# A change to a kernel

A Trainium2 kernel in raw Bass. Each change is traced through the code before it is run; then its result is given, and at the end why.

## The inputs

From the reference program:

~~~python
kernel_name = 'mk_macaron_d1_jaxref_r8_f296b4'
~~~

The reference program's inputs, by name, type and shape:

~~~text
L0_attn_x: float32 [4, 512, 128]
L0_attn_wq: float32 [128, 16, 64]
L0_attn_bq: float32 [16, 64]
L0_attn_wk: float32 [128, 16, 64]
L0_attn_bk: float32 [16, 64]
L0_attn_wv: float32 [128, 16, 64]
L0_attn_bv: float32 [16, 64]
L0_attn_wo: float32 [16, 64, 128]
L0_attn_bo: float32 [128]
L0_ffn_gate_w: float32 [128, 8]
L0_ffn_gate_b: float32 [8]
L0_ffn_w1: float32 [8, 128, 512]
L0_ffn_b1: float32 [8, 512]
L0_ffn_w2: float32 [8, 512, 128]
L0_ffn_b2: float32 [8, 128]
L0_ffn_ln_g: float32 [128]
L0_ffn_ln_b: float32 [128]
~~~

## The kernel

This version passes the check below. Parts that the changes do not touch are left out, as marked.

~~~python
from contextlib import ExitStack
import concourse.bass as bass
from concourse import mybir
ALU = mybir.AluOpType
ACT = mybir.ActivationFunctionType
F32 = mybir.dt.float32
F32R = mybir.dt.float32r
# ... lines 8 to 13 stand in the diff
BT = ST * P
BANK = 512
E = 8
HC = 4
HP = 8
NB = 4
# ... lines 20 to 28 left out
FFN1, ATT, FFN2 = 0, 1, 2
DENSE = {FFN1: 0, FFN2: 3}
SPARSE = {FFN1: (1, 2, 3), FFN2: (0, 1, 2)}
GROUPS = {FFN1: ((0,), (1, 2, 3)), FFN2: ((0,), (1,), (2,), (3,))}
JT = 12
BW = 256
DYN = 11
KB = E + DYN
CAP = JT * P
ROWS1 = KB * BW
ROWS2 = E * CAP + DYN * BW
# ... lines 40 to 46 left out
U_END1 = 2 * E + KB
# ... lines 48 to 101 left out
def timeline():
# ... lines 103 to 167 left out
    between = {s + 1: [("oT", NB - 1)],
               s + 3: [("stats", FFN2, 3)], s + 4: [("norm", FFN2, 3)], s + 5: [("xT", FFN2, 3, "C")],
               s + 6: [("gate", FFN2, 3, "C")], s + 7: tops(FFN2, 3)[:2], s + 8: tops(FFN2, 3)[2:] + [("exp", FFN2, 3)],
# ... lines 171 to 173 left out
               d + 6: [("comb", FFN2, 0), ("fstat", FFN2, 0)], d + 8: [("finish", FFN2, 0), *gathers(FFN2, 2), ("store", 0)],
               d + 9: [("comb", FFN2, 1), ("fstat", FFN2, 1)], d + 10: [("finish", FFN2, 1), ("store", 1)],
               d + 12: [("comb", FFN2, 2), ("fstat", FFN2, 2)], d + 14: [("finish", FFN2, 2), ("store", 2)]}
    run(s, U_LAST + 1, between, s + 2)
# ... lines 178 to 184 stand in the diff
    at = {st: i for i, st in enumerate(steps)}
    assert len(at) == len(steps)
    place, ring_use, uses, kinds = {}, {}, {"A": 0, "C": 0, "D": 0}, {}
    feature_use = {}
    for st in steps:
        k = st[0]
        place[st] = kinds.get(k, 0)
        kinds[k] = place[st] + 1
        ring = st[-1] if st[-1] in ("A", "C", "D") else ("A" if k in ("up", "K", "Q", "G", "z", "oT") else None)
# ... lines 194 to 200 left out
    for st in steps:
# ... lines 202 to 208 left out
    with ctx:
        def sb(name, shape, dt=F32, scope=ctx):
            return scope.enter_context(nc.sbuf_tensor(name, shape, dt))
        def sem(name):
            return ctx.enter_context(nc.semaphore(name))
        x = sb("x", [P, TILES, P])
        W = sb("W", [P, E, 2, 2, BANK], F32R)
        Ah = sb("Ah", [P, 2, 2 * BANK], F32R)
        Al = sb("Al", [P, 2, 2 * BANK], F32R)
        VW = sb("VW", [P, HP, 2 * P])
# ... lines 219 to 225 stand in the diff
        xh = sb("xh", [P, 2, BT], F32R)
        xl = sb("xl", [P, 2, BT], F32R)
        tok = sb("tok", [P, JT, P])
# ... lines 229 to 236 stand in the diff
        before = sb("before", [P, P], BF16)
        every = sb("every", [P, P], BF16)
        gain = sb("gain", [P, P])
        shift = sb("shift", [P, P])
# ... lines 241 to 247 stand in the diff
        gw = sb("gw", [P, E])
        gb = sb("gb", [P, E])
# ... lines 250 to 261 left out
        two = sb("two", [P, JT])
# ... lines 263 to 267 left out
        gL = sb("gL", [P, JT, E])
# ... lines 269 to 278 left out
        dy = sb("dy", [P, 2, JT], I32)
        nblk = sb("nblk", [P, E])
        thr = gX[:, 0:OVER, :].rearrange("p q e -> p (q e)").rearrange("p (e q) -> p e q", q=OVER)
        cum = sb("cum", [P, E])
        adj = sb("adj", [P, E])
        le = sb("le", [P, DYN, E])
        cuts = le[:, 0:E, :]
        ek = sb("ek", [P, DYN])
        bef = sb("bef", [P, DYN])
        val = sb("val", [P, DYN])
        tab = sb("tab", [P, 2, 2, 16], I32)
        probs = sb("probs", [P, E, ST])
# ... lines 291 to 315 left out
        km = sb("km", [P, 2, 2 * BANK])
        qm = sb("qm", [P, HP, BANK])
        oT = sb("oT", [P, BANK])
        zr = oT[:, 0:P]
        kxT = sb("kxT", [P, HP, P])
        Gs = sb("Gs", [P, HP, P])
        kt = sb("kt", [P, HP, P])
        zhl = sb("zhl", [P, 2, P], F32R)
        psA = ctx.enter_context(nc.psum_tensor("psA", [P, 2, 2 * BANK], F32))
        psB = ctx.enter_context(nc.psum_tensor("psB", [P, 2, BANK], F32))
        psC = ctx.enter_context(nc.psum_tensor("psC", [P, 2, BANK], F32))
        table = nc.dram_tensor("gate_table", [2, E * ST, P], F32, kind="Internal").ap()
        xs = [nc.dram_tensor("sorted1", [ROWS1, P], F32, kind="Internal").ap(),
              nc.dram_tensor("sorted2", [ROWS2, P], F32, kind="Internal").ap()]
        ys = [nc.dram_tensor("results1", [ROWS1, P], F32, kind="Internal").ap(),
              nc.dram_tensor("results2", [ROWS1, P], F32, kind="Internal").ap()]
        def ps(st):
            ring, n = ring_use[st]
            return psA[:, n % 2, :] if ring == "A" else psC[:, 1 if ring == "C" else 0, :]
        ksum_ps = psC[:, 0, BANK // 2:BANK // 2 + HP]
# ... lines 336 to 353 left out
        scattered = [sem("scattered1"), sem("scattered2")]
# ... lines 355 to 360 left out
        ident_ready = sem("ident_ready")
        route_consts = sem("route_consts")
        consts_ready = sem("consts_ready")
# ... lines 364 to 366 left out
        cols_ready = sem("cols_ready")
# ... lines 368 to 376 left out
        xh_ready = sem("xh_ready")
        xl_ready = sem("xl_ready")
        xg_ready = sem("xg_ready")
        logits_read = sem("logits_read")
# ... lines 381 to 396 left out
        down_done = sem("down_done")
# ... lines 398 to 401 left out
        x_final = sem("x_final")
        X_ready = sem("X_ready")
        feature_ready = sem("feature_ready")
        wo2_zero = sem("wo2_zero")
        prep_ready = sem("prep_ready")
# ... lines 407 to 411 left out
        ksum_full = sem("ksum_full")
        kt_added = sem("kt_added")
# ... lines 414 to 420 stand in the diff
        oT_ready = sem("oT_ready")
        dve_chain = sem("dve_chain")
# ... lines 423 to 433 left out
        def probs2_count(r, n):
            gi = next(i for i, ns in enumerate(GROUPS[r]) if n in ns)
            return place[("soft", r, gi)] + 1
        def is_dense(r, n):
            return r != ATT and DENSE[r] == n
        def ix(r):
            return 0 if r == FFN1 else 1
        def nth_of(st, kind_test):
            return sum(kind_test(s2) for s2 in steps[:at[st]])
        xl_count = {st: nth_of(st, lambda s2: s2[0] == "xT" and (s2[1] == ATT or is_dense(*s2[1:3]))) + 1
                    for st in steps if st[0] == "xT"}
        xg_count = {st: nth_of(st, lambda s2: s2[0] == "xT" and s2[1] != ATT) + 1 for st in steps if st[0] == "xT"}
        group_no, count = {}, 0
        for u, (r, kind, a, p) in enumerate(UNITS):
# ... lines 448 to 460 left out
        def y_tile(r, n, t):
            if is_dense(r, n):
                return ps(accT_step(r))[:, t * P:(t + 1) * P]
# ... lines 464 to 469 stand in the diff
            ring, n = ring_use[st]
            eng.wait_ge(full[ring], n + 1)
        def wait_left(eng, st):
            kind = st[0]
            if kind == "bias":
                eng.wait_ge(cols_ready, 1)
            elif kind == "xT":
                if st[1] != ATT:
                    eng.wait_ge(xg_ready, xg_count[st])
                if st[1] == ATT or is_dense(*st[1:3]):
                    eng.wait_ge(xl_ready, xl_count[st])
            elif kind == "gate":
                eng.wait_ge(logits_read, place[st] + 1)
# ... lines 483 to 549 left out
        def _(sp):
# ... lines 551 to 553 left out
            expert, row = {}, {}
            def load_xb(u):
                r, _, k, o = UNITS[u]
                s = sparse_no(u)
                if o == 0:
                    sp.wait_ge(scattered[ix(r)], 16 * 2 * JT)
                    if r == FFN2:
                        sp.wait_ge(feature_ready, len(feature_use))
                if o >= 4:
                    sp.wait_ge(xbT_full, s - 3)
                src = rows_of(r, k)
                sp.dma_start(xb[:, s % 4, :].rearrange("p (a d) -> p a d", a=2), src.rearrange("(a p) d -> p a d", p=P))\
                    .then_inc(xb_loaded[s % 4], 16)
            def rows_of(r, k):
                if r == FFN1:
# ... lines 569 to 575 stand in the diff
                if i in (0, DYN):
                    if r == FFN1:
                        wait_full(sp, ("VW", 3, "C"))
                    else:
# ... lines 580 to 591 stand in the diff
                i = dyn_no(u)
                if i == 0:
                    wait_full(sp, accT_step(FFN1))
                if i == DYN:
                    sp.wait_ge(out_done, NB * HP // 2)
# ... lines 597 to 603 stand in the diff
            sp.dma_start(x[:, ST:TILES, :], x_v[:, ST:TILES, :]).then_inc(x_loaded[1], 16)
            sp.dma_start(gw[:, :], gate_w).then_inc(small_loaded, 16)
            sp.dma_start(gb[:, :], gate_b.partition_broadcast(P)).then_inc(small_loaded, 16)
            for st in steps:
# ... lines 608 to 644 left out
                elif kind == "pb":
                    r, = a
                    if r == FFN2:
                        sp.wait_ge(down_done, U_DENSE[FFN2] - 1)
                    for e in range(2):
                        sp.wait_ge(table_stored, 16 * (place[st] + 1))
                        src = table[place[st], e * ST:(e + 1) * ST, :].rearrange("t p -> (t p)")
                        sp.dma_start(pb[:, e, :], src.partition_broadcast(P)).then_inc(pb_loaded[e], 16)
                elif kind == "mix" and UNITS[a[0]][2] < E - 2:
# ... lines 654 to 656 left out
                    src = table[ix(r), (e + 2) * ST:(e + 3) * ST, :].rearrange("t p -> (t p)")
                    sp.dma_start(pb[:, e % 2, :], src.partition_broadcast(P)).then_inc(pb_loaded[e % 2], 16)
                elif kind == "xb":
                    u, = a
# ... lines 661 to 677 stand in the diff
                    if unit == "s":
                        if o + 4 < KB:
                            load_xb(u + 4)
                        if k >= E and k - E + 2 < DYN:
# ... lines 682 to 701 left out
        def _(pe):
# ... lines 703 to 717 left out
            for st in steps:
# ... lines 719 to 740 left out
                elif kind == "route":
# ... lines 742 to 745 left out
                    T = s.stop - s.start
# ... lines 747 to 811 left out
                elif kind == "down":
# ... lines 813 to 820 left out
                    if unit == "d":
                        if p == 0:
                            wait_bank(gno)
                        for q in range(2):
                            c = 2 * p + q
                            cs = slice(c * P, (c + 1) * P)
                            hs = slice(q * BANK, (q + 1) * BANK)
                            last = split3(psB[:, gno % 2, :], W[:, k, 1, 0, cs], W[:, k, 1, 1, cs], hh[:, u % HS, hs], hl[:, u % HS, hs],
                                          c == 0, c == HC - 1)
                    else:
# ... lines 831 to 834 left out
                        for c in range(HC):
# ... lines 836 to 838 left out
                            hs = slice(c * BW, (c + 1) * BW)
# ... lines 840 to 851 left out
                elif kind == "accT":
                    r, ring = a
                    pe.wait_ge(acc_ready, place[st] + 1)
                    for t in range(ST):
                        last = nc.tensor.transpose(ps(st)[:, t * P:(t + 1) * P], acc[:, t * P:(t + 1) * P], ident[:, :])
                    last.then_inc(full[ring], 1)
                elif kind == "bvwo":
                    hf = a[0]
                    pe.wait_ge(prep_ready, 1)
                    pe.wait_ge(wo_loaded, 32)
                    for q in range(4):
                        c = 4 * hf + q
                        for j in range(2):
                            last = nc.tensor.matmul(ps(st)[:, q * P:(q + 1) * P], kt0[:, c, :], wo2[:, c, j * P:(j + 1) * P],
# ... lines 866 to 925 left out
                elif kind == "G":
                    n, = a
                    pe.wait_ge(kxT_ready, n + 1)
                    for h in range(2 * HP):
                        c, j = divmod(h, 2)
                        hs = slice(64 * j, 64 * j + 64)
# ... lines 932 to 934 left out
                elif kind == "den":
                    n, hf = a
                    pe.wait_ge(ksum_ready, n + 1)
                    pe.wait_ge(feature_ready, feature_use[("Q", n, 3)] + 1)
                    for c in range(4 * hf, 4 * hf + 4):
                        for q in range(4):
                            last = nc.tensor.matmul(den_ps[32 * q:32 * (q + 1), :], ksum[:, 32 * c:32 * (c + 1)],
                                                    qm[:, c, P * q:P * (q + 1)], start=(c == 0), stop=(c == HP - 1))
                    if hf == 1:
# ... lines 944 to 953 stand in the diff
                    pe.wait_ge(qz_ready, HP // 2 * n + j + 1)
                    pe.wait_ge(G_ready, n + 1)
# ... lines 956 to 969 left out
        def _(act):
# ... lines 971 to 979 left out
            for st in steps:
                kind, a = st[0], st[1:]
                if kind == "W0":
                    act.wait_ge((w1_loaded, w2_loaded)[a[0]], 16)
                    nc.scalar.copy(W[:, 0, a[0], 0, :], stage[:, 0, a[0], :]).then_inc(hi_split, 1)
                elif kind == "W" and 0 < a[0] < WU:
# ... lines 986 to 988 left out
                    nc.scalar.copy(dst, stage[:, u % 2, :, :]).then_inc(hi_split, 1)
                elif kind == "fill1":
                    act.wait_ge(zero_ready, 1)
                    act.dma_start(xs[0].rearrange("(p r) d -> p (r d)", p=P).rearrange("p (a n) -> p a n", a=8),
                                  Z.unsqueeze(1).to_broadcast([P, 8, ROWS1 // 8])).then_inc(filled[0], 16)
                elif kind == "bias":
                    wait_full(act, st)
                    nc.scalar.copy(cols[:, :], ps(st)[:, 0:57]).then_inc(cols_ready, 1)
# ... lines 997 to 1003 stand in the diff
                    for t in range(ST):
                        act.wait_ge(g_loaded[v][t], 32 * (c // 2 + 1))
                        nc.scalar.activation(g[:, v, 2 * t, :], g[:, v, 2 * t, :], ACT.Copy,
                                             scale=pr[:, ix(r), 0, off(r, n) + t:off(r, n) + t + 1]).then_inc(top1_scaled, 1)
                elif kind == "norm" and norm_by_act(*a):
# ... lines 1009 to 1018 left out
                    elif n == 3:
                        act.wait_ge(kv_done, ST * NB)
# ... lines 1021 to 1025 left out
                elif kind == "xT":
                    r, n, ring = a
                    wait_full(act, st)
                    if r == ATT or is_dense(r, n):
                        if r == ATT and n == 1:
                            wait_full(act, ("up", 2 * E - 1))
                        elif r == ATT and n >= 2:
                            wait_full(act, ("Q", n - 2, 3))
                            wait_full(act, ("K", n - 2, 3))
                        elif r == FFN2:
                            wait_full(act, ("Q", 2, 3))
                        nc.scalar.copy(xh[:, xslot(r, n), :], ps(st)[:, 0:BT]).then_inc(xh_ready, 1)
                    if r != ATT:
                        earlier = [s2 for s2 in steps[:at[st]] if s2[0] == "gate"]
                        if earlier:
                            wait_full(act, earlier[-1])
                        nc.scalar.copy(xg[:, :], ps(st)[:, 0:BT]).then_inc(xg_ready, 1)
                elif kind == "xb":
                    u, = a
                    s = sparse_no(u)
                    act.wait_ge(xbT_full, s + 1)
                    if s == KB:
                        act.wait_ge(feature_ready, len(feature_use))
                    if s % KB >= 2:
                        wait_full(act, ("up", u - 2))
                    nc.scalar.copy(xbh[:, s % 2, :], psC[:, 0, (s % 2) * BW:(s % 2 + 1) * BW]).then_inc(xbh_ready, 1)
                elif kind == "up":
                    u, = a
                    r, unit, k, p = UNITS[u]
                    if u == 0:
                        act.wait_ge(cols_ready, 1)
                    if u == U_SPARSE[FFN2]:
                        act.wait_ge(kv_done, NB * ST)
# ... lines 1059 to 1120 left out
                elif kind == "kvout":
                    n, = a
                    act.wait_ge(kv_done, ST * (n + 1))
                    if n == 0:
                        act.wait_ge(down_done, U_END1)
# ... lines 1126 to 1129 left out
                elif kind == "ksum":
                    n, = a
                    act.wait_ge(ksum_full, n + 1)
                    if n > 0:
                        act.wait_ge(den_full, n)
                        act.wait_ge(bias_ready, n)
# ... lines 1136 to 1142 stand in the diff
                    act.wait_ge(ksum_ready, n + 1)
                    if n > 0:
                        act.wait_ge(out_done, HP // 2 * n)
                    else:
                        act.wait_ge(down_done, U_END1)
# ... lines 1148 to 1163 stand in the diff
                    if n > 0:
                        wait_full(act, ("oT", n - 1))
                    nc.scalar.activation(oT[:, :], psC[:, 1, :], ACT.Identity, bias=cols[:, 56:57]).then_inc(oT_ready, 1)
        @block.vector
        def _(dve):
            link_count = [0]
            def link(ins):
                link_count[0] += 1
                ins.then_inc(dve_chain, 1)
                dve.wait_ge(dve_chain, link_count[0])
# ... lines 1174 to 1184 left out
            def bc(v, s):
                return v.unsqueeze(2).to_broadcast([P, s.stop - s.start, E])
            def rank_of(s):
                return order[:, :].unsqueeze(1).to_broadcast([P, s.stop - s.start, E])
# ... lines 1189 to 1195 stand in the diff
                    nc.vector.memset(tok[:, :, :].rearrange("p t d -> p (t d)")[:, 0:ROWS2 // 16], 0.0).then_inc(zero_ready, 1)
                elif kind == "stats":
# ... lines 1198 to 1208 left out
                elif kind == "W0":
                    dve.wait_ge(hi_split, a[0] + 1)
                    nc.vector.tensor_tensor(W[:, 0, a[0], 1, :], stage[:, 0, a[0], :], W[:, 0, a[0], 0, :].bitcast(F32),
                                            ALU.subtract).then_inc(w_ready if a[0] else w1_ready, 1)
                elif kind == "Wl":
                    u, = a
                    dve.wait_ge(hi_split, u + 2)
                    s = stage[:, u % 2, :, :]
# ... lines 1217 to 1243 stand in the diff
                        link(nc.vector.tensor_tensor(gA[:, s, :], gA[:, s, :], rank_of(s), ALU.mult))
                        link(nc.vector.tensor_reduce(gm2[:, s], gA[:, s, :], AX_X, ALU.max))
                    elif i == 1:
# ... lines 1247 to 1249 left out
                        nc.vector.tensor_tensor(ex[:, ix(r), full_s], gm2[:, s], gm1[:, s], ALU.subtract).then_inc(logits_ready, 1)
# ... lines 1251 to 1258 left out
                elif kind == "soft":
                    r, gi = a
# ... lines 1261 to 1273 left out
                elif kind == "route":
                    r, gi, ring = a
# ... lines 1276 to 1305 left out
                elif kind in ("slots", "dest"):
                    r = a[0]
                    s = tiles_of(r, a[1]) if kind == "slots" else slice(0, JT)
                    T = s.stop - s.start
# ... lines 1310 to 1394 left out
                    batch_stats(stats_of[("finish", r, n)], lambda t: y_tile(r, n, t))
                elif kind == "finish":
                    r, n = a
                    s = stats_of[st]
                    def tmp(t):
                        if is_dense(r, n):
                            return xg[:, t * P:(t + 1) * P]
                        return g[:, place[("comb", r, n)] % 2, 2 * t + 1, :]
                    dve.wait_ge(stats_ready, s + 1)
                    dve.wait_ge(ln_loaded, 32)
                    dve.wait_ge(route_consts, 2)
                    for t in range(ST):
                        last = nc.vector.scalar_tensor_tensor(tmp(t), y_tile(r, n, t), mv[:, s % 4, t, 0:1], gain[:, :], ALU.subtract, ALU.mult)
                    link(last)
                    dve.wait_ge(rstd_ready, s + 1)
                    dve.wait_ge(x_shifted, place[("shift", r, n)] + 1)
# ... lines 1411 to 1413 left out
                    last.then_inc(x_final, 1)
                elif kind == "shift":
# ... lines 1416 to 1418 left out
                    xb_ = x[:, ST * n:ST * (n + 1), :]
# ... lines 1420 to 1426 left out
                elif kind in ("Kf", "Qf"):
# ... lines 1428 to 1430 left out
                    if kind == "Kf":
                        ti = ST * n + i
                        if ti >= 2:
                            dve.wait_ge(kv_done, ti - 1)
                            dve.wait_ge(kt_added, adds_of(ti - 2))
                        dst = km[:, ti % 2, :]
                    else:
                        if n == 0:
                            dve.wait_ge(down_done, U_END1)
                        else:
                            dve.wait_ge(out_done, HP // 2 * (n - 1) + i + 1)
                        dst = qm[:, 2 * i:2 * i + 2, :].rearrange("p c n -> p (c n)")
                    linear = ps(("K", n, i)) if kind == "Kf" else R[:, fslot(k), :]
# ... lines 1444 to 1454 stand in the diff
                    nc.vector.tensor_scalar(zr, den_ps, ATT_EPS, None, ALU.add).then_inc(den_read, 1)
# ... lines 1456 to 1472 stand in the diff
            link_count = [0]
            def link(ins):
                link_count[0] += 1
                ins.then_inc(pool_chain, 1)
                pool.wait_ge(pool_chain, link_count[0])
            link(nc.gpsimd.memset(ident[:, :], 0.0))
            nc.gpsimd.affine_select(out=ident[:, :], in_=ident[:, :], compare_op=ALU.not_equal, fill=1.0, base=0,
                                    pattern=[[-1, P]], channel_multiplier=1)
            nc.gpsimd.memset(less1[:, :], -1.0)
            link(nc.gpsimd.memset(half[:, :], -0.5))
            pool.engine_nop().then_inc(ident_ready, 1)
            def route_constants():
# ... lines 1485 to 1497 left out
                nc.gpsimd.affine_select(out=tri[:, :, :], in_=tri[:, :, :], compare_op=ALU.is_ge, fill=0.0, base=0,
                                        pattern=[[1, E], [-1, E]], channel_multiplier=0)
                link(nc.gpsimd.affine_select(out=before[:, :], in_=every[:, :], compare_op=ALU.is_gt, fill=0.0, base=0,
                                             pattern=[[1, P]], channel_multiplier=-1))
                pool.engine_nop().then_inc(route_consts, 1)
            for st in steps:
# ... lines 1504 to 1525 left out
                elif kind == "scatter":
                    r, j = a
                    gi = next(i for i, _ in enumerate(GROUPS[r]) if tiles_of(r, i).start <= j < tiles_of(r, i).stop)
# ... lines 1529 to 1533 left out
                elif kind == "gather":
# ... lines 1535 to 1542 left out
                    else:
                        prior = next(s2 for s2 in steps if s2[0] == "comb" and place[s2] == c - 2)
                        pool.wait_ge(x_final, place[("finish", *prior[1:])] + 1)
# ... lines 1546 to 1551 left out
                elif kind == "consts":
                    nc.gpsimd.memset(wo2, 0.0).then_inc(wo2_zero, 1)
                    wait_full(pool, xT_step(FFN1, 0))
                    pool.wait_ge(ln_loaded, 32)
# ... lines 1556 to 1573 stand in the diff
                    pool.wait_ge(cols_ready, 1)
                    link(nc.gpsimd.memset(kt0[:, :, :], 0.0))
                    for hs in (slice(0, 64), slice(64, P)):
                        link(nc.gpsimd.tensor_copy(kt0[hs, :, hs], cols[hs, 48:56].unsqueeze(2).to_broadcast([64, HP, 64])))
# ... lines 1578 to 1584 stand in the diff
                    for row in (0, 32):
                        r1 = slice(row, row + 1)
                        link(nc.gpsimd.tensor_scalar(bk_rows[r1, :], bk_rows[r1, :], 1.0, 1.0, ALU.add, ALU.mult))
# ... lines 1588 to 1605 stand in the diff
_OUTS = [((4, 512, 128), 'float32')]
def kernel(**inputs):
# ... lines 1608 to 1613 left out
    for name in _INS:
        a = _np.ascontiguousarray(inputs[name])
        arrays[f"in_{name}_dram"] = a
        args.append(nc.dram_tensor(f"in_{name}_dram", a.shape, _mybir.dt.from_np(a.dtype), kind="ExternalInput").ap())
    for i, (shape, dtype) in enumerate(_OUTS):
        dt = _mybir.dt.from_np(_np.dtype(dtype))
        args.append(nc.dram_tensor(f"out_{i}_dram", shape, dt, kind="ExternalOutput").ap())
# ... lines 1621 to 1624 left out
~~~

## The check

Each version is built for the chip and then run in the instruction-level simulator with its race detector on. The run must end, and the outputs must be finite and agree with the reference within bounds. A version can fail by a data race, a semaphore race, a deadlock, NaN or inf, wrong values, a read of memory that it has not written, or a refusal by the build. The simulator fills memory that was never written with NaN and refuses most reads of bytes that still belong to an earlier tile. The race detector takes semaphore waits and drains, with what follows from them, as order. Queue order serves between TensorE's matmuls and transposes, except in the row-tile case below; on another engine it does not order a compute instruction's write after an earlier compute instruction's read, whatever the distance. It also counts as data races, when nothing orders them, two engines on one PSUM bank and 32-partition quadrant, reads included; two matmuls from different row tiles of one tiling mode into one bank and quadrant; and two Pool instructions in which different Q7 cores both read or both write the same 16 partitions, the cores being counted from each operand's start partition. A wait on an engine's compute instruction covers its earlier compute instructions. Most reads of SBUF or PSUM bytes last written under another tensor's name are refused, padding included.

## Change 1, to the kernel above

~~~diff
--- before.py
+++ after.py
@@ -8,6 +8,7 @@
 BF16 = mybir.dt.bfloat16
 I32 = mybir.dt.int32
 AX_X = mybir.AxisListType.X
+AX_XY = mybir.AxisListType.XY
 P = 128
 TILES = 16
 ST = 4
@@ -178,7 +179,31 @@
     down(U_LAST - 1)
     down(U_LAST)
     t += [("accT", FFN2, "C"), ("fstat", FFN2, 3), ("finish", FFN2, 3), ("store", 3)]
-    return t
+    return split(t)
+def split(t):
+    out = []
+    for st in t:
+        kind, a = st[0], st[1:]
+        if kind == "comb":
+            out.append(("top1", *a))
+        if kind == "denz":
+            if a[1] == 0:
+                out.append(("denz", a[0]))
+            continue
+        out.append(st)
+        if kind == "z":
+            out.append(("qz", *a))
+        elif kind == "xT":
+            out.append(("xl", *a[:2]))
+        elif kind == "oT":
+            out.append(("att", *a))
+        elif kind == "gate":
+            out.append(("logits", *a[:2]))
+        elif kind == "Kf" and a[1] > 0:
+            out.append(("kt", *a))
+        elif kind == "consts":
+            out.append(("picks",))
+    return out
 def kernel_body(nc: bass.Bass, x_in, wq, bq, wk, bk, wv, bv, wo, bo, gate_w, gate_b,
                         w1, b1, w2, b2, ln_g, ln_b, out):
     steps = timeline()
@@ -219,7 +244,7 @@
         loading = ExitStack()
         stage = sb("stage", [P, 2, 2, BANK], scope=loading)
         loading.close()
-        bkr = sb("bkr", [48, 2 * BANK], F32R)
+        bkr = sb("bkr", [P, 2 * BANK], F32R)
         bvwo = sb("bvwo", [P, HP, P])
         xn = sb("xn", [P, 2, ST, P])
         kt0 = xn[:, :, :, :].rearrange("p a t m -> p (a t) m")
@@ -229,8 +254,9 @@
         xg = sb("xg", [P, BT])
         g = sb("g", [P, 2, 2 * ST, P])
         wo2 = g[:, :, :, :].rearrange("p a t m -> p (a t m)").rearrange("p (c m) -> p c m", c=HP)
-        pick = sb("pick", [48, HP, P], F32R)
-        z2 = sb("z2", [48, BANK], F32R)
+        pick = sb("pick", [P, HP, P], F32R)
+        head = sb("head", [P, 2 * HP])
+        lower = sb("lower", [P, 1])
         ksum = sb("ksum", [P, HP * 32])
         kcol = sb("kcol", [P, HP])
         ident = sb("ident", [P, P])
@@ -241,7 +267,7 @@
         loading = ExitStack()
         rows = sb("rows", [57, P], scope=loading)
         loading.close()
-        ones2 = sb("ones2", [48, P], F32R)
+        ones2 = sb("ones2", [P, P], F32R)
         cols = sb("cols", [P, 57])
         cols_e = sb("cols_e", [P, E, HC + 1])
         cols_d = sb("cols_d", [P, 4, HC + 1])
@@ -414,7 +440,7 @@
         G_ready = sem("G_ready")
         den_full = sem("den_full")
         den_read = sem("den_read")
-        z_split = sem("z_split")
+        pick_ready = sem("pick_ready")
         z_ready = sem("z_ready")
         qz_ready = sem("qz_ready")
         out_done = sem("out_done")
@@ -464,6 +490,8 @@
             return g[:, place[("comb", r, n)] % 2, 2 * t, :]
         def xT_step(r, n):
             return next(st for st in steps if st[0] == "xT" and st[1:3] == (r, n))
+        def gate_step(r, n):
+            return next(st for st in steps if st[0] == "gate" and st[1:3] == (r, n))
         def accT_step(r):
             return next(st for st in steps if st[0] == "accT" and st[1] == r)
         def wait_full(eng, st):
@@ -569,7 +597,13 @@
                     return xs[0][k * BW:(k + 1) * BW, :]
                 if k < E:
                     return xs[1][k * CAP:k * CAP + BW, :]
-                return xs[1][bass.ds(row[k - E], BW), :]
+                if k not in row:
+                    row[k] = sp.value_load(tab[0:1, 1, 1, k - E:k - E + 1], min_val=0, max_val=ROWS2 - BW)
+                return xs[1][bass.ds(row[k], BW), :]
+            def expert_of(r, k):
+                if (r, k) not in expert:
+                    expert[r, k] = sp.value_load(tab[0:1, ix(r), 0, k - E:k - E + 1], min_val=0, max_val=E - 1)
+                return expert[r, k]
             def load_wd1(u):
                 r, _, k, _ = UNITS[u]
                 i = dyn_no(u)
@@ -580,12 +614,12 @@
                         sp.wait_ge(feature_ready, len(feature_use))
                 if i % DYN >= 2:
                     wait_full(sp, ("up", over_unit[i - 2]))
-                src = W[:, bass.ds(expert[r, k - E], 1), 0, :, :].rearrange("p e a n -> p (e a n)")
+                src = W[:, bass.ds(expert_of(r, k), 1), 0, :, :].rearrange("p e a n -> p (e a n)")
                 sp.dma_start(Wd1[:, i % 2, :, :].rearrange("p a n -> p (a n)").bitcast(F32), src.bitcast(F32))\
                     .then_inc(wd1_loaded[i % 2], 16)
                 if i >= 4:
                     sp.wait_ge(b_free, group_no[over_unit[i - 4]] + 1)
-                csrc = cols_e[:, bass.ds(expert[r, k - E], 1), :].rearrange("p e c -> p (e c)")
+                csrc = cols_e[:, bass.ds(expert_of(r, k), 1), :].rearrange("p e c -> p (e c)")
                 sp.dma_start(cols_d[:, i % 4, :], csrc).then_inc(cold_loaded[i % 4], 16)
             def load_wd2(u):
                 r, _, k, _ = UNITS[u]
@@ -597,7 +631,7 @@
                     sp.wait_ge(ksum_full, NB)
                 if i % DYN >= 2:
                     sp.wait_ge(down_done, over_unit[i - 2] + 1)
-                src = W[:, bass.ds(expert[r, k - E], 1), 1, :, :].rearrange("p e a n -> p (e a n)")
+                src = W[:, bass.ds(expert_of(r, k), 1), 1, :, :].rearrange("p e a n -> p (e a n)")
                 sp.dma_start(Wd2[:, i % 2, :, :].rearrange("p a n -> p (a n)").bitcast(F32), src.bitcast(F32))\
                     .then_inc(wd2_loaded[i % 2], 16)
             sp.dma_start(x[:, 0:ST, :], x_v[:, 0:ST, :]).then_inc(x_loaded[0], 16)
@@ -661,17 +695,15 @@
                     r, _, k, o = UNITS[u]
                     if o == 0:
                         first = [v for v in over_unit if UNITS[v][0] == r][:2]
+                        load_xb(u)
                         sp.wait_ge(tab_ready, ix(r) + 1)
-                        for i in range(DYN):
-                            expert[r, i] = sp.value_load(tab[0:1, ix(r), 0, i:i + 1], min_val=0, max_val=E - 1)
-                            if r == FFN2:
-                                row[i] = sp.value_load(tab[0:1, 1, 1, i:i + 1], min_val=0, max_val=ROWS2 - BW)
-                        for v in first:
-                            load_wd1(v)
-                        for v in range(u, u + 4):
-                            load_xb(v)
-                        for v in first:
-                            load_wd2(v)
+                        load_wd1(first[0])
+                        load_xb(u + 1)
+                        load_wd1(first[1])
+                        load_xb(u + 2)
+                        load_xb(u + 3)
+                        load_wd2(first[0])
+                        load_wd2(first[1])
                 elif kind == "up":
                     u, = a
                     r, unit, k, o = UNITS[u]
@@ -944,10 +976,14 @@
                         last.then_inc(den_full, 1)
                 elif kind == "z":
                     n, j = a
+                    pe.wait_ge(pick_ready, 1)
                     pe.wait_ge(z_ready, n + 1)
                     for q in range(2):
                         c = 2 * j + q
-                        last = nc.tensor.matmul(ps(st)[:, q * BANK:(q + 1) * BANK], pick[:, c, :], z2[:, :], start=True, stop=True)
+                        for t in range(ST):
+                            rows_t = slice(32 * t, 32 * (t + 1))
+                            last = nc.tensor.matmul(ps(st)[:, q * BANK + t * P:q * BANK + (t + 1) * P], pick[rows_t, c, :], zhl[rows_t, 1, :],
+                                                    start=True, stop=True)
                     last.then_inc(full["A"], 1)
                 elif kind == "out":
                     n, j = a
@@ -997,7 +1033,7 @@
                     act.wait_ge(cols_ready, 1)
                     nc.scalar.copy(cols_e[:, :, 0:HC], cols[:, 0:E * HC].rearrange("p (e c) -> p e c", c=HC))
                     nc.scalar.copy(cols_e[:, :, HC:HC + 1], cols[:, 32:40].unsqueeze(2)).then_inc(cols_e_ready, 1)
-                elif kind == "comb":
+                elif kind == "top1":
                     r, n = a
                     c, v = place[st], place[st] % 2
                     act.wait_ge(probs2_ready, probs2_count(r, n))
@@ -1136,7 +1172,8 @@
                     nc.scalar.copy(kcol[:, :], ksum_ps)
                     for j in range(2):
                         hs = slice(64 * j, 64 * j + 64)
-                        last = nc.scalar.copy(ksum[hs, j:j + 34 * HP - 33:34], ksum_ps[hs, :])
+                        for d in (0, 16):
+                            last = nc.scalar.copy(ksum[hs, d + j:d + j + 34 * HP - 33:34], ksum_ps[hs, :])
                     last.then_inc(ksum_ready, 1)
                 elif kind == "gs":
                     n, = a
@@ -1148,16 +1185,6 @@
                     for c in range(HP):
                         last = nc.scalar.activation(Gs[:, c, :], bvwo[:, c, :], ACT.Copy, scale=kcol[:, c:c + 1])
                     last.then_inc(bias_ready, 1)
-                elif kind == "denz" and a[1] == 1:
-                    n = a[0]
-                    act.wait_ge(z_split, n + 1)
-                    if n > 0:
-                        wait_full(act, ("z", n - 1, 3))
-                    for q in range(4):
-                        for k in range(2):
-                            last = nc.scalar.copy(z2[32 * k:32 * k + 16, q * P:(q + 1) * P],
-                                                  zhl[32 * q:32 * q + 16, k, :].bitcast(F32))
-                    last.then_inc(z_ready, 1)
                 elif kind == "outc":
                     n, = a
                     act.wait_ge(out_done, HP // 2 * (n + 1))
@@ -1189,7 +1216,6 @@
             for st in steps:
                 kind, a = st[0], st[1:]
                 if kind == "W" and a[0] == 0:
-                    nc.vector.memset(z2[:, :].bitcast(F32), 0.0)
                     nc.vector.memset(Z, 0.0).then_inc(zero_ready, 1)
                 elif kind == "fill":
                     dve.wait_ge(scattered[0], 16 * 2 * JT)
@@ -1217,27 +1243,28 @@
                     h, l = (W[:, u, :, 0, :], W[:, u, :, 1, :]) if u < E else (
                         Ah[:, u - E, :].rearrange("p (a n) -> p a n", a=2), Al[:, u - E, :].rearrange("p (a n) -> p a n", a=2))
                     nc.vector.tensor_tensor(l, s, h.bitcast(F32), ALU.subtract).then_inc(w_ready, 1)
-                elif kind == "xT":
-                    r, n, ring = a
+                elif kind == "xl":
+                    r, n = a
                     if r == ATT or is_dense(r, n):
+                        src = xT_step(r, n)
                         v = xslot(r, n)
-                        dve.wait_ge(xh_ready, xl_count[st])
+                        dve.wait_ge(xh_ready, xl_count[src])
                         if r != ATT:
-                            dve.wait_ge(xg_ready, xg_count[st])
-                        nc.vector.tensor_tensor(xl[:, v, :], ps(st)[:, 0:BT], xh[:, v, :].bitcast(F32), ALU.subtract).then_inc(xl_ready, 1)
-                elif kind == "gate":
-                    r, n, ring = a
-                    wait_full(dve, st)
+                            dve.wait_ge(xg_ready, xg_count[src])
+                        nc.vector.tensor_tensor(xl[:, v, :], ps(src)[:, 0:BT], xh[:, v, :].bitcast(F32), ALU.subtract).then_inc(xl_ready, 1)
+                elif kind == "logits":
+                    r, n = a
+                    wait_full(dve, gate_step(r, n))
                     dve.wait_ge(small_loaded, 32)
                     j = off(r, n) % JT
-                    nc.vector.tensor_tensor(gL[:, j:j + ST, :], ps(st)[:, 0:ST * E].rearrange("p (t e) -> p t e", e=E),
+                    nc.vector.tensor_tensor(gL[:, j:j + ST, :], ps(gate_step(r, n))[:, 0:ST * E].rearrange("p (t e) -> p t e", e=E),
                                             gb[:, :].unsqueeze(1).to_broadcast([P, ST, E]), ALU.add).then_inc(logits_read, 1)
                 elif kind == "top":
                     r, gi, i = a
                     full_s = tiles_of(r, gi)
                     s = slice(full_s.start % JT, full_s.start % JT + full_s.stop - full_s.start)
                     if i == 0:
-                        dve.wait_ge(logits_read, sum(s2[0] == "gate" for s2 in steps[:at[st]]))
+                        dve.wait_ge(logits_read, max(place[gate_step(r, n)] for n in GROUPS[r][gi]) + 1)
                         dve.wait_ge(route_consts, 1)
                         link(nc.vector.tensor_reduce(gm1[:, s], gL[:, s, :], AX_X, ALU.max))
                         link(nc.vector.tensor_tensor(gA[:, s, :], gL[:, s, :], bc(gm1[:, s], s), ALU.is_equal))
@@ -1444,11 +1471,31 @@
                     nc.vector.scalar_tensor_tensor(dst, X[:, fslot(k), :], 1.0, linear, ALU.min,
                                                    ALU.max if kind == "Kf" else ALU.add)\
                         .then_inc(feature_ready, 1)
-                elif kind == "denz" and a[1] == 0:
-                    n = a[0]
+                elif kind == "kt":
+                    n, i = a
+                    dve.wait_ge(feature_ready, feature_use[("K", n, i)] + 1)
+                    ktf = kt[:, :, :].rearrange("p c m -> p (c m)")
+                    if i > 1:
+                        dve.wait_ge(kt_added, (ST - 1) * n + i - 1)
+                    elif n == 0:
+                        dve.wait_ge(down_done, U_END1)
+                    else:
+                        dve.wait_ge(ksum_full, n)
+                    first = km[:, (ST * n) % 2, :] if i == 1 else ktf
+                    nc.vector.tensor_tensor(ktf, first, km[:, (ST * n + i) % 2, :], ALU.add).then_inc(kt_added, 1)
+                elif kind == "picks":
+                    dve.wait_ge(ident_ready, 1)
+                    nc.vector.tensor_reduce(head[:, :], ident[:, :].rearrange("p (b h) -> p h b", h=2 * HP), AX_X, ALU.add)
+                    link(nc.vector.tensor_reduce(lower[:, :], ident[:, :].rearrange("p (b l h) -> p l b h", l=2, h=2 * HP)[:, 1, :, :],
+                                                 AX_XY, ALU.add))
+                    nc.vector.tensor_scalar(lower[:, :], lower[:, :], -1.0, None, ALU.mult)
+                    nc.vector.tensor_copy(pick[:, :, :].rearrange("p c (j m) -> p (c j) m", j=2),
+                                          head[:, :].unsqueeze(2).to_broadcast([P, 2 * HP, P // 2])).then_inc(pick_ready, 1)
+                elif kind == "denz":
+                    n, = a
                     if n > 0:
                         wait_full(dve, ("oT", n - 1))
-                        dve.wait_ge(z_ready, n)
+                        wait_full(dve, ("z", n - 1, 3))
                     else:
                         dve.wait_ge(down_done, U_END1)
                     dve.wait_ge(den_full, n + 1)
@@ -1456,17 +1503,18 @@
                     dve.wait_ge(den_read, n + 1)
                     link(nc.vector.reciprocal(zr, zr))
                     link(nc.vector.tensor_copy(zhl[:, 0, :], zr))
-                    nc.vector.tensor_tensor(zhl[:, 1, :], zr, zhl[:, 0, :].bitcast(F32), ALU.subtract).then_inc(z_split, 1)
-                elif kind == "z":
+                    nc.vector.scalar_tensor_tensor(zhl[:, 1, :], zhl[:, 0, :].bitcast(F32), lower[:, 0:1], zr, ALU.mult, ALU.add)\
+                        .then_inc(z_ready, 1)
+                elif kind == "qz":
                     n, j = a
-                    wait_full(dve, st)
+                    wait_full(dve, ("z", n, j))
                     q2 = qm[:, 2 * j:2 * j + 2, :].rearrange("p c n -> p (c n)")
-                    nc.vector.tensor_tensor(q2, q2, ps(st), ALU.mult).then_inc(qz_ready, 1)
-                elif kind == "oT":
+                    nc.vector.tensor_tensor(q2, q2, ps(("z", n, j)), ALU.mult).then_inc(qz_ready, 1)
+                elif kind == "att":
                     n, = a
-                    wait_full(dve, st)
+                    wait_full(dve, ("oT", n))
                     xb_ = x[:, ST * n:ST * (n + 1), :]
-                    nc.vector.tensor_tensor(xb_, xb_, ps(st)[:, 0:BANK].rearrange("p (t d) -> p t d", t=ST),
+                    nc.vector.tensor_tensor(xb_, xb_, ps(("oT", n))[:, 0:BANK].rearrange("p (t d) -> p t d", t=ST),
                                             ALU.add).then_inc(att_added, 1)
         @block.gpsimd
         def _(pool):
@@ -1556,18 +1604,12 @@
                     link(nc.gpsimd.tensor_scalar(gain[:, :], gain[:, :], 0.5, 1.0, ALU.mult, ALU.mult))
                     link(nc.gpsimd.tensor_scalar(shift[:, :], shift[:, :], 0.5, 1.0, ALU.mult, ALU.mult))
                     pool.engine_nop().then_inc(route_consts, 1)
-                    flat = kt0[0:48, :, :].rearrange("k c m -> k (c m)")
                     pool.wait_ge(cols_ready, 1)
-                    link(nc.gpsimd.memset(flat, 0.0))
-                    nc.gpsimd.memset(flat[0:1, 0:P], 1.0)
-                    link(nc.gpsimd.memset(flat[32:33, 0:P], 1.0))
-                    link(nc.gpsimd.tensor_scalar(ones2[:, :], flat[:, 0:P], 1.0, 1.0, ALU.mult, ALU.mult))
-                    link(nc.gpsimd.memset(flat[:, 0:P], 0.0))
-                    v = kt0[0:48, :, :].rearrange("k c (j m) -> k c j m", j=2)
-                    for row in (0, 32):
-                        link(nc.gpsimd.affine_select(out=v, in_=v, compare_op=ALU.not_equal, fill=1.0, base=-row,
-                                                     pattern=[[-2, HP], [-1, 2], [0, P // 2]], channel_multiplier=1))
-                    link(nc.gpsimd.tensor_scalar(pick[:, :, :].rearrange("k c m -> k (c m)"), flat, 1.0, 1.0, ALU.mult, ALU.mult))
+                    two_rows = kt0[:, 0, :]
+                    link(nc.gpsimd.memset(two_rows, 0.0))
+                    nc.gpsimd.memset(two_rows[0:1, :], 1.0)
+                    link(nc.gpsimd.memset(two_rows[32:33, :], 1.0))
+                    link(nc.gpsimd.tensor_scalar(ones2[:, :], two_rows, 1.0, 1.0, ALU.mult, ALU.mult))
                     nc.gpsimd.memset(ones[:, :], 1.0)
                     nc.gpsimd.memset(ksum[:, :], 0.0).then_inc(consts_ready, 1)
                 elif kind == "prep":
@@ -1578,7 +1620,7 @@
                     pool.engine_nop().then_inc(prep_ready, 1)
                 elif kind == "kbias":
                     wait_fold(pool)
-                    bk_rows = kt0[0:48, :, :].rearrange("p c m -> p (c m)")
+                    bk_rows = kt0[:, :, :].rearrange("p c m -> p (c m)")
                     nc.gpsimd.memset(bk_rows, 0.0).then_inc(kt0_zero, 1)
                     pool.wait_ge(bk_loaded, 32)
                     pool.wait_ge(w_ready, WU)
@@ -1588,18 +1630,6 @@
                     link(nc.gpsimd.tensor_scalar(bkr[:, :], bk_rows, 1.0, 1.0, ALU.mult, ALU.mult))
                     link(nc.gpsimd.tensor_tensor(bkr[32:33, :], bk_rows[32:33, :], bkr[32:33, :].bitcast(F32), ALU.subtract))
                     pool.engine_nop().then_inc(bk1_ready, 1)
-                elif kind == "Kf" and a[1] > 0:
-                    n, i = a
-                    pool.wait_ge(feature_ready, feature_use[("K", n, i)] + 1)
-                    ktf = kt[:, :, :].rearrange("p c m -> p (c m)")
-                    if i > 1:
-                        pool.wait_ge(kt_added, (ST - 1) * n + i - 1)
-                    elif n == 0:
-                        pool.wait_ge(down_done, U_END1)
-                    else:
-                        pool.wait_ge(ksum_full, n)
-                    first = km[:, (ST * n) % 2, :] if i == 1 else ktf
-                    nc.gpsimd.tensor_tensor(ktf, first, km[:, (ST * n + i) % 2, :], ALU.add).then_inc(kt_added, 1)
 _INS = ['L0_attn_x', 'L0_attn_wq', 'L0_attn_bq', 'L0_attn_wk', 'L0_attn_bk', 'L0_attn_wv', 'L0_attn_bv', 'L0_attn_wo',
         'L0_attn_bo', 'L0_ffn_gate_w', 'L0_ffn_gate_b', 'L0_ffn_w1', 'L0_ffn_b1', 'L0_ffn_w2', 'L0_ffn_b2',
         'L0_ffn_ln_g', 'L0_ffn_ln_b']
~~~

### Trace

1. Hunks in order.
- `AX_XY` is a new reduce axis.
- `split(t)` rewrites the step list. It adds `top1`, `qz`, `xl`, `att`, `logits`, `kt` and `picks`, and reduces `denz` to one step per n.
- `bkr`, `pick` and `ones2` grow to 128 partitions. `z2` goes; `head` [P,16] and `lower` [P,1] arrive.
- Semaphore `z_split` goes and `pick_ready` arrives. `gate_step` is a new helper.
- SP: the `value_load`s become lazy and the prologue loads are interleaved.
- PE `z`: one matmul per q becomes four, over partition groups of `pick` and `zhl`.
- ACT: `comb` becomes `top1`, `ksum` is written twice (d = 0, 16), and the `denz` copies go.
- DVE: the z2 memset goes, steps are renamed, `kt` comes over from Pool, and `picks` and a new `denz` arrive.
- Pool: `consts` is simplified, `kbias` covers 128 rows, and the `Kf` adds go.

2. Space and names. Per partition, `z2` gives back 512·4 = 2048 bytes, while `head` and `lower` take 64 + 4. Growing the partition count of the other three costs no bytes per partition. Growth is not a concern.

3. Timeline. Do duplicate steps break `assert len(at) == len(steps)`? The new tuples carry their parent's distinguishing arguments: `("qz", n, j)`, `("xl", r, n)`, `("kt", n, i)`. `denz` is emitted only for a[1] == 0, so once per n. The last element of each new tuple is an integer, or "picks", so none matches a ring letter. `place[("top1", r, n)]` counts in the same order as `comb`, so `v = place[st] % 2` keeps its value.

4. SP prologue. `load_xb(u)` for o = 0 has k below E, a static source, and waits `scattered` itself. `expert_of` first runs in `load_wd1(first[0])`, after `sp.wait_ge(tab_ready, ix(r) + 1)`. `row[k]` is loaded only for k ≥ E in FFN2, which comes later on the same queue. `tab` is indexed by ix(r), so the two phases read different slices. The order of waits among the first loads changes, but xb loads with o < 4 wait on nothing that the Wd1 loads supply in the printed lines. No cycle appears.

5. `top`, `logits` and `xl`. `max(place[gate_step(r, n)] ...) + 1` equals the number of gates up to the last of the group, and each `logits` step increments `logits_read` once, in gate order if the list keeps it, which `split` does by placing it directly after its gate. `xl` uses `xl_count[src]` of the xT step, the same number as before.

6. `picks`. `ident_ready` is awaited before `ident` is read. `head[p,h]` sums ident over columns b·16 + h, so it is 1 where p % 16 = h. `lower` is 1 where (p // 16) is odd, then −1 after the multiply. The link on the second reduce covers the first, so `head` is complete before `tensor_copy`. Is the in-place multiply of `lower` complete before `denz` reads it as a scalar? The Trainium skill says a same-engine read-after-write of a per-partition scalar can be stale; but `denz` reaches that read after `link(nc.vector.reciprocal(zr, zr))`, whose wait covers earlier DVE instructions. That order holds.

7. Values. `ksum[hs, d + j : d + j + 239 : 34]` puts head 2c + j into columns 32c + 2c + j + d. For d = 16, j = 1, c = 7 the last is 17 + 238 = 255, inside 256. So each 32-row den group holds 16 heads twice, and `zr` has no unwritten rows. `zhl[:,1,:] = hi·lower + zr` gives zr in rows 0..15, rounded on write to F32R, and zr − hi in rows 16..31. `pick[p,c,64j..]` is head[p, 2c+j], so a 32-row contraction adds hi and lo for head 2c + j. The arithmetic is sound.

8. `kt` on DVE. It waits on `feature_ready` for its own Kf, then `(ST-1)n + i - 1` for i > 1, or `ksum_full` n, as on Pool. For n = 0, i = 1 it waits `down_done`; for i = 2 it waits 1; for n = 3, i = 3 it waits 11, and the tenth and eleventh adds were issued before it on the same queue. These waits are met. `bkr` and `bk_rows` are both filled over 128 rows before use, and `ones2` is copied from a fully zeroed `two_rows` with rows 0 and 32 at one. The matmul that consumes them is left out.

9. PE `z`, n = 0, j = 0, q = 0. `rows_t = slice(32 * t, 32 * (t + 1))` gives t = 0: stationary `pick[0:32, 0, :]`, moving `zhl[0:32, 1, :]`, output `ps[:, 0:128]`. t = 1 has partitions 32..63 and output columns 128..255; t = 2 has 64..95 and 256..383; t = 3 has 96..127 and 384..511. A slot of `psA` is 1024 fp32, so columns 0..511 are exactly one 2 KiB bank, and every output covers all 128 partitions, hence all four quadrants. Operands are F32R, K = 32, M = 128, N = 128, one bank each: legal shapes in themselves, starting at 0/32/64/96.

10. Does anything order these four? The row tile comes from the operands' start partition, so the four are row tiles (0,0), (32,0), (64,0), (96,0) of one mode. Between them the loop has no wait: `pick_ready` and `z_ready` precede the loop and only `last.then_inc(full["A"], 1)` follows. Disjoint columns do not help, because the hazard goes by bank and quadrant. The Trainium skill's PSUM page says that different row tiles may not access the same bank at once, and that software must synchronise them; two such writes raise the collision error. The check counts precisely this pair, and queue order between TensorE instructions is not accepted across row tiles of one tiling mode in one bank and quadrant.

11. Could separate starting bits hide it, or could another pairing apply? `start=True, stop=True` controls accumulation bits only. With nothing accumulated, bit clearing does no harm to values, but the access conflict remains. For q = 1 the same happens in the other bank, and every (n, j) repeats it. The old single matmul over 48 partitions had no sibling row tile in its bank.

12. Remaining removal: the old `denz` on ACT waited `("z", n-1, 3)` before rewriting z2; the new DVE `denz` has that wait before rewriting `zhl`, and the `zr` bytes in `oT` are guarded by `("oT", n-1)`. Closed.

13. Weighing. The values work out, the waits are reachable and the moved work is ordered. The one fault is in `z`: four row tiles write one `psA` bank in the same quadrants with no semaphore between them, on every schedule. The forecast is a data race reported at the first `z` step of the attention phase.

Verdict before the run: it fails with a data race (chance of passing: 7 in 100).

### Result

The version failed with a data race.

~~~text
PsumBankConflict: PSUM bank conflict (core 0): PE WRITE(psA) and the earlier PE WRITE(psA) both use PSUM bank 2, partitions 0-31, and nothing orders them: the earlier instruction is PE instruction #955 and engine PE is only synchronized with PE instructions through #938. PSUM collision: two Tensor Engine matmuls from different row tiles (stationary operands at SBUF partitions 0 and 32, tiling mode 32x128) write the same PSUM bank quadrant (partitions 0-127 and 0-127) without ordering. The PE array runs different row tiles of one tiling mode concurrently; on trn2 this is NRT error 1004 (PSUM_COLLISION) at 4 or more fp32 columns per matmul and silently wrong sums at 1-2 columns.
Prior Instruction I-2406 :  PE Matmult wait:S[z_ready]>=1 out=[dt.float32@psA_set+1024:[[2048, 128], [1, 128]]] in=[dt.float32r@zhl_set+128:[[256, 32], [1, 128]], dt.float32r@pick_set:[[1024, 32], [1, 128]]] start_tensor_calc=True stop_tensor_calc=True tile_size=(32, 128) tile_position=(0, 0) 
Current Instruction I-2407 :  PE Matmult out=[dt.float32@psA_set+1152:[[2048, 128], [1, 128]]] in=[dt.float32r@zhl_set+8320:[[256, 32], [1, 128]], dt.float32r@pick_set+32768:[[1024, 32], [1, 128]]] start_tensor_calc=True stop_tensor_calc=True tile_size=(32, 128) tile_position=(32, 0) 
~~~

## Why change 1 failed

Another version passed the same check. Against the failing version (the hunks that bear on the fault; 6 others are left out):

~~~diff
--- before.py
+++ after.py
@@ -255,7 +255,7 @@
         g = sb("g", [P, 2, 2 * ST, P])
         wo2 = g[:, :, :, :].rearrange("p a t m -> p (a t m)").rearrange("p (c m) -> p c m", c=HP)
         pick = sb("pick", [P, HP, P], F32R)
-        head = sb("head", [P, 2 * HP])
+        zq = sb("zq", [P, BANK], F32R)
         lower = sb("lower", [P, 1])
         ksum = sb("ksum", [P, HP * 32])
         kcol = sb("kcol", [P, HP])
@@ -346,7 +347,7 @@
         kxT = sb("kxT", [P, HP, P])
         Gs = sb("Gs", [P, HP, P])
         kt = sb("kt", [P, HP, P])
-        zhl = sb("zhl", [P, 2, P], F32R)
+        zh = sb("zh", [P, P], F32R)
         psA = ctx.enter_context(nc.psum_tensor("psA", [P, 2, 2 * BANK], F32))
         psB = ctx.enter_context(nc.psum_tensor("psB", [P, 2, BANK], F32))
         psC = ctx.enter_context(nc.psum_tensor("psC", [P, 2, BANK], F32))
@@ -980,10 +981,7 @@
                     pe.wait_ge(z_ready, n + 1)
                     for q in range(2):
                         c = 2 * j + q
-                        for t in range(ST):
-                            rows_t = slice(32 * t, 32 * (t + 1))
-                            last = nc.tensor.matmul(ps(st)[:, q * BANK + t * P:q * BANK + (t + 1) * P], pick[rows_t, c, :], zhl[rows_t, 1, :],
-                                                    start=True, stop=True)
+                        last = nc.tensor.matmul(ps(st)[:, q * BANK:(q + 1) * BANK], pick[:, c, :], zq[:, :], start=True, stop=True)
                     last.then_inc(full["A"], 1)
                 elif kind == "out":
                     n, j = a
@@ -1216,6 +1216,7 @@
             for st in steps:
                 kind, a = st[0], st[1:]
                 if kind == "W" and a[0] == 0:
+                    nc.vector.memset(zq[:, :].bitcast(F32), 0.0)
                     nc.vector.memset(Z, 0.0).then_inc(zero_ready, 1)
                 elif kind == "fill":
                     dve.wait_ge(scattered[0], 16 * 2 * JT)
@@ -1502,9 +1512,12 @@
                     nc.vector.tensor_scalar(zr, den_ps, ATT_EPS, None, ALU.add).then_inc(den_read, 1)
                     dve.wait_ge(den_read, n + 1)
                     link(nc.vector.reciprocal(zr, zr))
-                    link(nc.vector.tensor_copy(zhl[:, 0, :], zr))
-                    nc.vector.scalar_tensor_tensor(zhl[:, 1, :], zhl[:, 0, :].bitcast(F32), lower[:, 0:1], zr, ALU.mult, ALU.add)\
-                        .then_inc(z_ready, 1)
+                    link(nc.vector.tensor_copy(zh[:, :], zr))
+                    for t in range(ST):
+                        q = slice(32 * t, 32 * (t + 1))
+                        last = nc.vector.scalar_tensor_tensor(zq[q, t * P:(t + 1) * P], zh[q, :].bitcast(F32), lower[q, 0:1], zr[q, :],
+                                                              ALU.mult, ALU.add)
+                    last.then_inc(z_ready, 1)
                 elif kind == "qz":
                     n, j = a
                     wait_full(dve, ("z", n, j))
~~~

The `z` loop issues four matmuls per `q`, each taking `pick[rows_t, c, :]` and `zhl[rows_t, 1, :]` with `rows_t = slice(32 * t, 32 * (t + 1))`. The stationary operands start at partitions 0, 32, 64 and 96, so they are four row tiles. Each writes 128 columns, all inside one 512-column bank, across all 128 partitions. The message names the first pair: I-2406 at `psA_set+1024` and I-2407 at `psA_set+1152`, tile positions (0, 0) and (32, 0). Nothing between them waits; only `last.then_inc(full["A"], 1)` signals.

The deciding rule, on the skill's PSUM page and in the message, is that different row tiles of one tiling mode may not write one bank and quadrant unordered, and queue order does not help. Disjoint columns do not help either. The kernel before the change issued one matmul over 48 partitions per bank.

The repair restores one matmul, `pick[:, c, :], zq[:, :]`. `zq` is cleared by `nc.vector.memset(zq[:, :].bitcast(F32), 0.0)` and filled only in its diagonal blocks, so a 128-row contraction gives the same columns. That cures the fault: only one row tile remains per bank.

A run on a chip would be harmed: the page measures error 1004 at four or more columns per matmul, and here there are 128. This kernel on a chip: not run.

The trace in hindsight. The forecast was right. Steps 9 and 10 decided it: start partitions 0, 32, 64 and 96, outputs of 128 columns in one bank, and no wait between them. Recounted without error: 17 + 238 = 255, the wait value 11 for n = 3, i = 3, and columns 384..511. The message's operands (`zhl_set+8320`, that is 32·256 + 128, and `pick_set+32768`, that is 32·1024) are the t = 1 slices of step 9. The consumer of `ones2` in step 8 rests on left-out lines, as that step says. The run stops at the first conflict, so the value arguments of steps 4 to 8, and the wait arguments for what comes after it, stay unsettled by it.

To carry over. When one matmul is split along the contraction partitions into several that write different columns of one PSUM bank, check the start partitions of the stationary operands: different row tiles of one tiling mode in one bank and quadrant need a wait or an explicit drain between them, whatever columns they write.
